# A change to a kernel

A Trainium2 kernel in Tile for eight cores. Each change is traced through the code before it is run; then its result is given, and at the end why.

## The inputs

From the reference program:

~~~python
kernel_name = 'mk_seq_preln_d1_jaxref_r8_f16ede'
~~~

The reference program's inputs, by name, type and shape, before any split over the cores:

~~~text
L0_attn_x: bfloat16 [8, 256, 256]
L0_attn_Wq: bfloat16 [256, 256]
L0_attn_bq: bfloat16 [256]
L0_attn_Wk: bfloat16 [256, 256]
L0_attn_bk: bfloat16 [256]
L0_attn_Wv: bfloat16 [256, 256]
L0_attn_bv: bfloat16 [256]
L0_attn_Wo: bfloat16 [256, 256]
L0_attn_bo: bfloat16 [256]
L0_ffn_router_w: bfloat16 [256, 8]
L0_ffn_w1: bfloat16 [8, 256, 1024]
L0_ffn_w2: bfloat16 [8, 512, 256]
L0_ffn_w_gate: bfloat16 [256, 1024]
L0_ffn_w_up: bfloat16 [256, 1024]
L0_ffn_w_down: bfloat16 [1024, 256]
~~~

## The kernel

This version passes the check below.

~~~python
import concourse.bass as bass
import concourse.tile as tile
from concourse import mybir
from concourse.dve_ops import TENSOR_MUL_SAT
from concourse.kernels.custom_comms.operand import get_peer_info
from concourse.libnrt import ArmIdentity
from concourse.masks import make_identity
AF = mybir.ActivationFunctionType
ALU = mybir.AluOpType
ET = mybir.EngineType
BF = mybir.dt.bfloat16
F16 = mybir.dt.float16
F32 = mybir.dt.float32
I32 = mybir.dt.int32
U32 = mybir.dt.uint32
GROUPS = [list(range(8))]
BIG = 3.0e38
def input_shard_spec():
    return {"L0_attn_x": (("core_a", "core_b", "hbm"), None, None)}
def kernel(tc: tile.TileContext, ins: dict, outs: list) -> None:
    nc = tc.nc
    out = outs[0]
    by_logical = {a.logical: a.pa for a in (ArmIdentity(k, n=128) for k in range(128))}
    x_d = ins["L0_attn_x"]
    with tc.sbuf_pool(name="w", bufs=1) as wp, tc.sbuf_pool(name="a", bufs=1) as ap, tc.sbuf_pool(
        name="t", bufs=3
    ) as tp, tc.psum_pool(name="ps", bufs=1) as ps, tc.manual_schedule(
        engines={ET.PE, ET.Activation, ET.DVE, ET.SP, ET.Pool}
    ):
        xt = ap.tile([128, 2, 256], BF, name="xt")
        wraw = {n: wp.tile([128, 2, 256], BF, name=f"wr_{n}") for n in "kvqo"}
        ball = ap.tile([128, 4, 256], BF, name="ball")
        nc.vector.memset(ball[:].bitcast(F32), 0.0)
        brow = {n: ball[:, i, :] for i, n in enumerate("kqvo")}
        wr = ap.tile([128, 2, 8], BF, name="wr")
        def load_w(n):
            nc.sync.dma_start(out=wraw[n][:], in_=ins[f"L0_attn_W{n}"][:, :].rearrange("(j p) d -> p j d", p=128))
        def load_b(n, eng):
            eng.dma_start(out=brow[n][0:1], in_=ins[f"L0_attn_b{n}"][:].unsqueeze(0))
        def load_k(name, src, nk):
            t = wp.tile([128, nk, src.shape[-1]], BF, name=name)
            nc.sync.dma_start(out=t[:], in_=src.rearrange("(k p) e -> p k e", p=128))
            return t
        nc.sync.dma_start(out=xt[:], in_=x_d[0].rearrange("(j p) d -> p j d", p=128))
        load_w("k")
        load_w("v")
        load_w("q")
        wg = load_k("wg", ins["L0_ffn_w_gate"][:, :], 2)
        load_b("q", nc.sync)
        load_w("o")
        load_b("o", nc.sync)
        nc.sync.dma_start(out=wr[:], in_=ins["L0_ffn_router_w"][:, :].rearrange("(k p) e -> p k e", p=128))
        wu = load_k("wu", ins["L0_ffn_w_up"][:, :], 2)
        w1, w2, wd = [], [], []
        for e in range(8):
            w1.append(load_k(f"w1_{e}", ins["L0_ffn_w1"][e], 2))
            if e == 7:
                w2.append(load_k("w2_6", ins["L0_ffn_w2"][6], 4))
                wd.append(load_k("wd0", ins["L0_ffn_w_down"][0:512, :], 4))
            if e != 6:
                w2.append(load_k(f"w2_{e}", ins["L0_ffn_w2"][e], 4))
        wd.append(load_k("wd1", ins["L0_ffn_w_down"][512:1024, :], 4))
        zb = ap.tile([128, 512], BF, name="zb")
        nc.vector.memset(zb[:].bitcast(F32), 0.0)
        onesb = ap.tile([128, 256], BF, name="onesb")
        nc.vector.memset(onesb[:], 1.0)
        m1 = ap.tile([128, 1], F32, name="m1")
        nc.vector.memset(m1[:], -1.0)
        eps = ap.tile([128, 1], F32, name="eps")
        nc.vector.memset(eps[:], 1e-5)
        nc.scalar.preload_act_table_set("natural_log_exp_and_others")
        nc.vector.memset(ball[32:33, 0:2, :], 1.0)
        for n in "kv":
            load_b(n, nc.gpsimd)
        ident = ap.tile([128, 128], BF, name="ident")
        make_identity(nc, ident[:])
        uinc = ap.tile([128, 256], BF, name="uinc")
        nc.gpsimd.affine_select(uinc[:], onesb[:], pattern=[[1, 256]], compare_op=ALU.is_ge, fill=0.0, base=0, channel_multiplier=-1)
        ustr = ap.tile([128, 128], BF, name="ustr")
        nc.gpsimd.affine_select(ustr[:], onesb[:, 0:128], pattern=[[1, 128]], compare_op=ALU.is_gt, fill=0.0, base=0, channel_multiplier=-1)
        pair = [(0, 2), (1, 3), (6, 7)]
        def bank(where, shape=(128, 2, 256), dt=F32):
            return ps.tile(list(shape), dt, name=f"b{where}")
        def clear(t, n=1):
            for _ in range(n):
                nc.tensor.matmul(t[:].rearrange("p a b -> p (a b)"), lhsT=zb[:, 0:128], rhs=zb[:], start=True, stop=True)
        y5 = bank(5)
        clear(y5, 4)
        wT = {}
        wps = {}
        def transpose_w(n, where):
            wps[n] = bank(where, dt=BF)
            for et in range(2):
                for k in range(2):
                    nc.tensor.transpose(wps[n][:, k, et * 128:(et + 1) * 128], wraw[n][:, et, k * 128:(k + 1) * 128], ident[:])
            wT[n] = wp.tile([128, 2, 256], BF, name=f"wT_{n}")
        def bn(src, tag):
            st = tp.tile([128, 6], F32, name=f"st{tag}")
            nc.vector.bn_stats(st[:], src)
            return st
        def scales(st, tag):
            mv = tp.tile([128, 2], F32, name=f"mv{tag}")
            nc.vector.bn_aggr(mv[:], st[:])
            rs = tp.tile([128, 1], F32, name=f"rs{tag}")
            ln = tp.tile([128, 1], F32, name=f"ln{tag}")
            nc.scalar.activation(ln[:], mv[:, 1:2], AF.Ln, bias=eps[:])
            nc.scalar.activation(rs[:], ln[:], AF.Exp, scale=-0.5)
            return mv, rs
        def stats(src, tag):
            return scales(bn(src, tag), tag)
        def norm(dst, src, mv, rs):
            nc.vector.tensor_scalar(dst, src, mv[:, 0:1], rs[:], ALU.subtract, ALU.mult)
        def tok(j):
            return slice(j * 128, (j + 1) * 128)
        def transpose_tok(src, j, where):
            p_ = bank(where, (128, 2, 128), BF)
            for k in range(2):
                nc.tensor.transpose(p_[:, k, :], src[:, j, k * 128:(k + 1) * 128], ident[:])
            return p_
        xn = ap.tile([128, 2, 256], BF, name="xn")
        xnT = ap.tile([128, 2, 256], BF, name="xnT")
        transpose_w("k", 0)
        transpose_w("v", 2)
        transpose_w("q", 1)
        mr = [stats(xt[:, j, :], "1") for j in range(2)]
        for j in range(2):
            norm(xn[:, j, :], xt[:, j, :], *mr[j])
        xp = [transpose_tok(xn, 0, 7), transpose_tok(xn, 1, 3)]
        nc.scalar.activation(wT["k"][:], wps["k"][:], AF.Copy)
        nc.vector.tensor_copy(xnT[:, :, tok(0)], xp[0][:])
        nc.vector.tensor_copy(wT["q"][:], wps["q"][:])
        nc.vector.tensor_copy(xnT[:, :, tok(1)], xp[1][:])
        nc.scalar.activation(wT["v"][:], wps["v"][:], AF.Copy)
        f32t = lambda name: ap.tile([128, 2, 256], F32, name=name)
        ek, eq, phk, phq = f32t("ek"), f32t("eq"), f32t("phk"), f32t("phq")
        kv = ap.tile([128, 2, 256], BF, name="kv")
        ctx = ap.tile([128, 2, 2, 128], BF, name="ctx")
        x1 = ap.tile([128, 2, 256], F32, name="x1")
        h = ap.tile([128, 2, 256], BF, name="h")
        hT = ap.tile([128, 2, 256], BF, name="hT")
        def proj_tok(n, j, where):
            p_ = bank(where, (128, 256))
            for k in range(2):
                nc.tensor.matmul(p_[:], lhsT=xnT[:, k, tok(j)], rhs=wT[n][:, k, :], start=(k == 0), stop=False)
            nc.tensor.matmul(p_[:], lhsT=onesb[:, 0:128], rhs=brow[n], start=False, stop=True)
            return p_
        def proj_q(j, where):
            p_ = bank(where, (128, 2, 128))
            for et in range(2):
                for k in range(2):
                    nc.tensor.matmul(p_[:, et, :], lhsT=wT["q"][:, k, tok(et)], rhs=xnT[:, k, tok(j)], start=(k == 0), stop=False)
                nc.tensor.matmul(p_[:, et, :], lhsT=brow["q"][:, tok(et)], rhs=onesb[:, 0:128], start=False, stop=True)
            return p_
        def flat(t):
            return t.rearrange("p a b -> p (a b)")
        def exp1(dst, p_):
            nc.scalar.activation(dst, p_, AF.Exp, bias=m1[:])
        def elu1(dst, e_, p_):
            nc.vector.scalar_tensor_tensor(dst, e_, 1.0, p_, ALU.min, ALU.max)
        def cumsum(j, where):
            p_ = bank(where, (128, 2, 128))
            for et in range(2):
                if j:
                    nc.tensor.matmul(p_[:, et, :], lhsT=kv[:, 0, tok(et)], rhs=onesb[:, 0:128], start=True, stop=False)
                nc.tensor.matmul(p_[:, et, :], lhsT=kv[:, j, tok(et)], rhs=uinc[:, 0:128], start=(j == 0), stop=True)
            return p_
        def residual(j, where):
            p_ = bank(where, (128, 256))
            nc.tensor.matmul(p_[:], lhsT=onesb[:, 0:128], rhs=brow["o"], start=True, stop=False)
            nc.tensor.matmul(p_[:], lhsT=ident[:], rhs=xt[:, j, :], start=False, stop=False)
            return p_
        def proj_o(j):
            for k in range(2):
                nc.tensor.matmul(px1[j][:], lhsT=ctx[:, j, k, :], rhs=wT["o"][:, k, :], start=False, stop=(k == 1))
        pk = [proj_tok("k", 0, 6)]
        pv = [proj_tok("v", 0, 4)]
        pq = [proj_q(0, 7)]
        transpose_w("o", 1)
        exp1(ek[:, 0, :], pk[0][:])
        exp1(eq[:, 0, :], flat(pq[0][:]))
        elu1(phk[:, 0, :], ek[:, 0, :], pk[0][:])
        nc.vector.tensor_tensor(kv[:, 0, :], phk[:, 0, :], pv[0][:], ALU.mult)
        elu1(phq[:, 0, :], eq[:, 0, :], flat(pq[0][:]))
        pk.append(proj_tok("k", 1, 0))
        pv.append(proj_tok("v", 1, 2))
        pq.append(proj_q(1, 3))
        pcs = [cumsum(0, 6)]
        exp1(ek[:, 1, :], pk[1][:])
        nc.scalar.activation(wT["o"][:], wps["o"][:], AF.Copy, scale=0.25)
        exp1(eq[:, 1, :], flat(pq[1][:]))
        elu1(phk[:, 1, :], ek[:, 1, :], pk[1][:])
        nc.vector.tensor_tensor(flat(ctx[:, 0]), phq[:, 0, :], flat(pcs[0][:]), ALU.mult)
        px1 = [residual(0, 7), residual(1, 1)]
        proj_o(0)
        nc.vector.tensor_tensor(kv[:, 1, :], phk[:, 1, :], pv[1][:], ALU.mult)
        pcs.append(cumsum(1, 4))
        clear(y5, 3)
        elu1(phq[:, 1, :], eq[:, 1, :], flat(pq[1][:]))
        st = [bn(px1[0][:], "2")]
        nc.vector.tensor_tensor(flat(ctx[:, 1]), phq[:, 1, :], flat(pcs[1][:]), ALU.mult)
        mr = [scales(st[0], "2")]
        proj_o(1)
        nc.scalar.activation(x1[:, 0, :], px1[0][:], AF.Copy)
        st.append(bn(px1[1][:], "2"))
        clear(y5, 4)
        mr.append(scales(st[1], "2"))
        norm(h[:, 0, :], px1[0][:], *mr[0])
        xp = [transpose_tok(h, 0, 6)]
        nc.scalar.activation(hT[:, :, tok(0)], xp[0][:], AF.Copy)
        nc.scalar.preload_act_table_set("silu_and_others")
        clear(y5, 2)
        iota8 = ap.tile([128, 2, 8], F32, name="iota8")
        nc.gpsimd.iota(iota8[:], pattern=[[0, 2], [1, 8]], base=0, channel_multiplier=0, allow_small_or_imprecise_dtypes=True)
        iota = ap.tile([128, 512], F16, name="iota")
        nc.gpsimd.iota(iota[:], pattern=[[1, 512]], base=0, channel_multiplier=0, allow_small_or_imprecise_dtypes=True)
        xall = ap.tile([128, 2, 768], BF, name="xall")
        nc.gpsimd.memset(xall[:, :, 512:768], 0.0)
        parts = [range(1, 4), range(4, 8)]
        every = [[ap.tile([128, len(p), 256], BF, name=f"every{j}{i}") for i, p in enumerate(parts)] for j in range(2)]
        mx = ap.tile([128, 2, 8], F32, name="mx")
        ix = ap.tile([128, 2, 8], U32, name="ix")
        oh = ap.tile([128, 2, 2, 8], F32, name="oh")
        gt = ap.tile([128, 2, 2, 8], F32, name="gt")
        mg = ap.tile([128, 2, 2, 8], BF, name="mg")
        def logits(j, where):
            pl = bank(where, (128, 8))
            for k in range(2):
                nc.tensor.matmul(pl[:], lhsT=hT[:, k, tok(j)], rhs=wr[:, k, :], start=(k == 0), stop=(k == 1))
            return pl
        def top(j, pl):
            nc.vector.max(mx[:, j, :], pl[:])
            nc.vector.max_index(ix[:, j, :], mx[:, j, :], pl[:])
        def one_hot(j):
            ixb = ix[:, j, 0:2].unsqueeze(2).broadcast_to([128, 2, 8])
            nc.vector.tensor_tensor(oh[:, :, j, :], iota8[:], ixb, ALU.is_equal)
            nc.vector.tensor_tensor(gt[:, :, j, :], iota8[:], ixb, ALU.is_gt)
        def masks(j):
            nc.vector.tensor_tensor(mg[:, j, 0, :], oh[:, 0, j, :], oh[:, 1, j, :], ALU.add)
            nc.vector.tensor_tensor(mg[:, j, 1, :], gt[:, 0, j, :], gt[:, 1, j, :], ALU.add)
        acts = ap.tile([128, 8, 256], BF, name="acts")
        def glu_mm(j, m, dst, w, part=range(4)):
            for i in part:
                for k in range(2):
                    c = (m + i) * 128
                    nc.tensor.matmul(dst[:, i, :], lhsT=w[:, k, c:c + 128], rhs=hT[:, k, tok(j)], start=(k == 0), stop=(k == 1))
        def counts(w0, w1):
            pp = bank(w0, (128, 2, 8))
            pc = bank(w1, (1, 2, 8))
            for j in range(2):
                nc.tensor.matmul(pc[:].rearrange("p a b -> p (a b)"), lhsT=onesb[:, 0:1], rhs=mg[:, j].rearrange("p a b -> p (a b)"), start=(j == 0), stop=(j == 1))
            first = True
            for j in range(2):
                mms = [(ustr, mg[:, j, 0, :]), (onesb, mg[:, 0, 1, :]), (onesb, mg[:, 1, 1, :])]
                if j:
                    mms.append((onesb, mg[:, 0, 0, :]))
                for w, r in mms:
                    nc.tensor.matmul(pp[:, j, :], lhsT=w[:, 0:128], rhs=r, start=first, stop=False, skip_group_check=True)
                    first = False
            return pp, pc
        sgs = []
        def glu_silu(g):
            sgs.append(tp.tile([128, 4, 128], BF, name="sgs", bufs=4))
            nc.scalar.activation(sgs[-1][:], g[:], AF.Silu)
        def glu_mul(i, eng, u):
            nc_eng = nc.vector if eng else nc.gpsimd
            nc_eng.tensor_tensor(acts[:, 4 * (i % 2):4 * (i % 2) + 4, tok(i // 2)], sgs[i][:], u, ALU.mult)
        def view4(t):
            return t[:].rearrange("p a b -> p (a b)").rearrange("p (c d) -> p c d", c=4)
        G = [bank(i, (128, 4, 128)) for i in (0, 7)]
        U = [bank(i, (128, 4, 128)) for i in (2, 3)]
        norm(h[:, 1, :], px1[1][:], *mr[1])
        xp.append(transpose_tok(h, 1, 4))
        nc.vector.tensor_copy(hT[:, :, tok(1)], xp[1][:])
        pl0 = logits(0, 3)
        glu_mm(0, 0, G[0], wg)
        pl1 = logits(1, 6)
        top(0, pl0)
        nc.vector.max(mx[:, 1, :], pl1[:])
        one_hot(0)
        nc.vector.max_index(ix[:, 1, :], mx[:, 1, :], pl1[:])
        masks(0)
        one_hot(1)
        masks(1)
        glu_mm(0, 0, U[0], wu)
        glu_mm(0, 4, G[1], wg)
        glu_mm(0, 4, U[1], wu, range(0, 2))
        pp, pc = counts(4, 6)
        glu_mm(0, 4, U[1], wu, range(2, 4))
        dl = ap.tile([128, 2], F32, name="dl")
        nc.vector.tensor_tensor(dl[:], mx[:, :, 0], mx[:, :, 1], ALU.subtract)
        glu_silu(G[0])
        glu_silu(G[1])
        u1 = ap.tile([128, 4, 128], BF, name="u1")
        nc.scalar.activation(u1[:], U[1][:], AF.Copy)
        glu_mul(0, 1, U[0][:])
        nc.scalar.activation(x1[:, 1, :], px1[1][:], AF.Copy)
        th = ap.tile([128, 2], F32, name="th")
        nc.scalar.activation(th[:], dl[:], AF.Tanh, scale=0.5)
        y4 = bank(4)
        ytiles = [y4, y5]
        G.append(bank(0, (128, 4, 128)))
        U.append(view4(y5))
        glu_mm(1, 0, G[2], wg)
        tab = ap.tile([1, 2, 8], I32, name="tab")
        nc.vector.tensor_scalar(tab[:, 0, :], pc[:, 0, :], 1.0, None, ALU.max)
        nc.vector.tensor_copy(tab[:, 1, :], pc[:, 1, :])
        slot = ap.tile([128, 2, 2], F32, name="slot")
        sl = ap.tile([128, 2, 2, 8], F32, name="sl")
        nc.vector.tensor_tensor(sl[:], oh[:], pp[:].unsqueeze(1).broadcast_to([128, 2, 2, 8]), ALU.mult)
        nc.vector.tensor_reduce(slot[:], sl[:], mybir.AxisListType.X, ALU.add)
        P = ap.tile([128, 2, 512], BF, name="P")
        pj = [[ap.tile([128, 512], BF, name=f"pj{j}{c}") for c in range(2)] for j in range(2)]
        for j in range(2):
            for c in range(2):
                nc.vector.tensor_scalar(pj[j][c][:], iota[:], slot[:, c, j:j + 1], None, ALU.is_equal)
            if j:
                nc.vector.tensor_tensor(P[:, j, :], pj[j][0][:], pj[j][1][:], ALU.add)
            else:
                for i in (slice(0, 256), slice(256, 512)):
                    nc.gpsimd.tensor_tensor(P[:, j, i], pj[j][0][:, i], pj[j][1][:, i], ALU.add)
        glu_mul(1, 0, u1[:])
        s12 = ap.tile([128, 2, 2], BF, name="s12")
        nc.vector.tensor_scalar(s12[:, 0, :], th[:], 0.5, 0.5, ALU.mult, ALU.add)
        nc.vector.tensor_scalar(s12[:, 1, :], th[:], -0.5, 0.5, ALU.mult, ALU.add)
        def load(row, eng, lo, hi):
            return nc.values_load_multi_w_load_instructions(
                tab[0:1, row, :], [eng], min_val=lo, max_val=hi,
                skip_runtime_bounds_check_because="counts and offsets of 512 sorted pairs")[1]
        glu_mm(1, 0, U[2], wu)
        glu_silu(G[2])
        G.append(bank(1, (128, 4, 128)))
        U.append(view4(y4))
        glu_mm(1, 4, G[3], wg)
        glu_mm(1, 4, U[3], wu)
        glu_silu(G[3])
        ndv = load(0, ET.DVE, 1, 256)
        odv = load(1, ET.DVE, 0, 512)
        glu_mul(2, 1, U[2])
        glu_mul(3, 1, U[3])
        npl = load(1, ET.Pool, 0, 512)
        nac = load(0, ET.Activation, 1, 256)
        oac = load(1, ET.Activation, 0, 512)
        npe = load(0, ET.PE, 1, 256)
        sh, sa, sd = [], [], []
        for regs, eng, n, pat in ((sh, nc.tensor, npe, lambda v: [(1, v)]), (sa, nc.scalar, nac, lambda v: [(1, v), (256, 2)]),
                                  (sd, nc.vector, ndv, lambda v: [(256, 2), (1, v)])):
            regs += [eng.shape_register(e) for e in range(8)]
            for e in range(0, 8, 4):
                eng.move_shape(regs[e:e + 4], [pat(n[i]) for i in range(e, e + 4)])
        px = [bank(6), bank(7)]
        for i in range(2):
            for k in range(2):
                for j in (1, 0):
                    nc.tensor.matmul(px[i][:, k, :], lhsT=h[:, j, k * 128:(k + 1) * 128], rhs=P[:, j, i * 256:(i + 1) * 256], start=(j == 1), stop=(j == 0))
        nc.scalar.activation(xall[:, :, 0:256], px[0][:], AF.Copy)
        nc.vector.tensor_copy(xall[:, :, 256:512], px[1][:])
        xe, acte = [None] * 8, [None] * 8
        yb = [ap.tile([128, 768], BF, name=f"yb{k}") for k in range(2)]
        def rows_in(e):
            if e == 0:
                xe[e] = xall[:, :, 0:256]
                return
            xe[e] = tp.tile([128, 2, 256], BF, name="xe")
            if e < 2:
                nc.vector.tensor_copy(xe[e][:], xall[:, :, bass.ds(odv[e], 256)])
            else:
                nc.gpsimd.tensor_copy(xe[e][:], xall[:, :, bass.ds(npl[e], 256)])
        turns = [(0, 2), (0, 2), (1, 0), (2, 1), (0, 2), (1, 0), (2, 1), (0, 1)]
        def expert_in(e, part=(0, 2)):
            if acte[e] is None:
                acte[e] = tp.tile([128, 4, 256], BF, name="acte")
            act = acte[e]
            for m in part:
                g, u = (bank(i) for i in pair[turns[e][m // 2]])
                for dst, c0 in ((g, 0), (u, 512)):
                    for i in range(2):
                        for k in range(2):
                            c = c0 + (m + i) * 128
                            nc.tensor.matmul(
                                dst[:, i, :].shape_from_register(sh[e]), lhsT=w1[e][:, k, c:c + 128],
                                rhs=xe[e][:, k, :].shape_from_register(sh[e]), start=(k == 0), stop=(k == 1))
                sg = tp.tile([128, 2, 256], BF, name="sg", bufs=4)
                nc.scalar.activation(sg[:].shape_from_register(sa[e]), g[:].shape_from_register(sa[e]), AF.Silu)
                av, uv, sv = (t.rearrange("p i n -> p n i").shape_from_register(sd[e]) for t in (act[:, m:m + 2, :], u[:], sg[:]))
                nc.vector.custom_op(TENSOR_MUL_SAT, out=av, in0=uv, in1=sv, s0=BIG, s1=-BIG)
        def expert_out(e):
            y = [t[:, 0, :] for t in ytiles]
            def mm(k, m):
                nc.tensor.matmul(y[k].shape_from_register(sh[e]), lhsT=w2[e][:, m, k * 128:(k + 1) * 128],
                                 rhs=acte[e][:, m, :].shape_from_register(sh[e]), start=(m == 0), stop=(m == 3))
            if e == 7:
                for m in range(4):
                    for k in range(2):
                        mm(k, m)
            for k in range(2):
                if e < 7:
                    for m in range(4):
                        mm(k, m)
                if k and (e % 2 or e == 6):
                    nc.vector.tensor_copy(yb[k][:, bass.ds(odv[e], 256)], y[k])
                else:
                    nc.scalar.activation(yb[k][:, bass.ds(oac[e], 256)], y[k], AF.Copy)
        rows_in(0)
        rows_in(1)
        rows_in(2)
        pst = bank(3, (128, 4, 256), BF)
        for s in range(4):
            for j in range(2):
                nc.tensor.transpose(pst[:, s, tok(j)], P[:, j, s * 128:(s + 1) * 128], ident[:])
        ST = ap.tile([128, 4, 256], BF, name="ST")
        sw = ap.tile([128, 4], F32, name="sw")
        ys = ap.tile([128, 4, 256], BF, name="ys")
        nc.scalar.activation(ST[:, 0:2, :], pst[:, 0:2, :], AF.Copy)
        expert_in(0)
        psw = bank(1, (128, 4))
        for s in range(4):
            for i in range(4):
                nc.tensor.matmul(psw[:, s:s + 1], lhsT=pj[i // 2][i % 2][:, s * 128:(s + 1) * 128], rhs=s12[:, i % 2, i // 2:i // 2 + 1],
                                 start=(s == 0 and i == 0), stop=False, skip_group_check=True)
        nc.vector.tensor_copy(sw[:], psw[:])
        nc.vector.tensor_copy(ST[:, 2:4, :], pst[:, 2:4, :])
        pf = []
        def down(i, j, part=range(4)):
            for m in part:
                nc.tensor.matmul(pf[j], lhsT=acts[:, 4 * i + m, tok(j)], rhs=wd[i][:, m, :], start=(i == 0 and m == 0), stop=False, skip_group_check=True)
        def y_rows(i, where):
            for s in (2 * i, 2 * i + 1):
                p_ = bank(where[s % 2], (128, 256), BF)
                for k in range(2):
                    nc.tensor.transpose(p_[:, k * 128:(k + 1) * 128], yb[k][:, s * 128:(s + 1) * 128], ident[:])
                if s % 2:
                    nc.vector.tensor_scalar(ys[:, s, :], p_[:], sw[:, s:s + 1], None, ALU.mult)
                else:
                    nc.scalar.activation(ys[:, s, :], p_[:], AF.Copy, scale=sw[:, s:s + 1])
        def scatter(i, j):
            for s in (2 * i, 2 * i + 1):
                nc.tensor.matmul(pf[j], lhsT=ST[:, s, tok(j)], rhs=ys[:, s, :], start=False, stop=(s == 3), skip_group_check=True)
        for e in range(7):
            if 0 < e < 6:
                rows_in(e + 2)
            if e == 6:
                b6, b7 = bank(6), bank(7)
                pf += [b6[:, 0, :], b7[:, 0, :]]
            if e < 6:
                expert_in(e + 1)
                expert_out(e)
        expert_in(7, [0])
        expert_out(6)
        expert_in(7, [2])
        down(0, 0)
        y_rows(0, (0, 2))
        expert_out(7)
        scatter(0, 0)
        down(0, 1, range(0, 2))
        y_rows(1, (1, 3))
        down(1, 0)
        mine = [ap.tile([128, 256], BF, name=f"mine{j}") for j in range(2)]
        for j in range(2):
            if j:
                down(0, 1, range(2, 4))
                down(1, 1)
                scatter(0, 1)
            scatter(1, j)
            nc.vector.tensor_tensor(mine[j][:], pf[j], x1[:, j, :], ALU.add)
        with tc.collective(replica_groups=GROUPS, shared_outs=[t[:] for j in range(2) for t in every[j]], sems=4) as cc:
            for arm in tc.SwitchCoreId([ET.Pool, ET.SP, ET.Activation], n=128):
                r = arm.logical % 8
                root = by_logical[arm.logical - r]
                if r == 0:
                    cc.wait_entry_barrier(synchronizes=[])
                    for j in range(2):
                        for i, p in enumerate(parts):
                            total = sum(bin(get_peer_info(by_logical[arm.logical + q], root).peer_dma_mask).count("1") for q in p)
                            cc.wait_inc(cc.sems[2 * j + i], total, acquire=[every[j][i][:]])
                    os = [out[:, tok(j), :].rearrange("r p d -> p r d") for j in range(2)]
                    for j in range(2):
                        nc.sync.dma_start(out=os[j][:, 0, :], in_=mine[j][:])
                    for j, o in enumerate(os):
                        for eng, p, t in zip((nc.sync, nc.scalar), parts, every[j]):
                            eng.dma_start(out=o[:, p.start:p.stop, :], in_=t[:])
                else:
                    to = get_peer_info(arm.pa, root)
                    i = 0 if r in parts[0] else 1
                    for j in range(2):
                        cc.remote_dma(every[j][i][:, r - parts[i].start, :], mine[j][:], remote_sem=cc.sems[2 * j + i], pid=to.peer_pid,
                                      routing_id=to.peer_routing_id, dma_engine_mask=to.peer_dma_mask)
~~~

## The check

Each version is built for the chip and then run in the instruction-level simulator with its race detector on. The run must end, and the outputs must be finite and agree with the reference within bounds. A version can fail by a data race, a semaphore race, a deadlock, NaN or inf, wrong values, a read of memory that it has not written, or a refusal by the build. The simulator fills memory that was never written with NaN and refuses most reads of bytes that still belong to an earlier tile. Tile gives a tile its slot at its first write; tiles of one tag take their slots in the order in which the code first writes them, while other ready work may be reordered; a deadlock over slots is found when the kernel is built.

## Change 1, to the kernel above

~~~diff
--- before.py
+++ after.py
@@ -341,12 +341,14 @@
         nac = load(0, ET.Activation, 1, 256)
         oac = load(1, ET.Activation, 0, 512)
         npe = load(0, ET.PE, 1, 256)
-        sh, sa, sd = [], [], []
-        for regs, eng, n, pat in ((sh, nc.tensor, npe, lambda v: [(1, v)]), (sa, nc.scalar, nac, lambda v: [(1, v), (256, 2)]),
-                                  (sd, nc.vector, ndv, lambda v: [(256, 2), (1, v)])):
-            regs += [eng.shape_register(e) for e in range(8)]
-            for e in range(0, 8, 4):
-                eng.move_shape(regs[e:e + 4], [pat(n[i]) for i in range(e, e + 4)])
+        sh, sa, sd, ca, cd = [], [], [], [], []
+        def shapes(regs, eng, n, pat, which=range(8), base=0):
+            regs += [eng.shape_register(base + e) for e in range(len(which))]
+            for i in range(0, len(which), 4):
+                eng.move_shape(regs[i:i + 4], [pat(n[e]) for e in which[i:i + 4]])
+        shapes(sh, nc.tensor, npe, lambda v: [(1, v)])
+        shapes(sa, nc.scalar, nac, lambda v: [(1, v), (256, 2)])
+        shapes(sd, nc.vector, ndv, lambda v: [(256, 2), (1, v)])
         px = [bank(6), bank(7)]
         for i in range(2):
             for k in range(2):
@@ -396,10 +398,15 @@
                 if e < 7:
                     for m in range(4):
                         mm(k, m)
-                if k and (e % 2 or e == 6):
-                    nc.vector.tensor_copy(yb[k][:, bass.ds(odv[e], 256)], y[k])
-                else:
-                    nc.scalar.activation(yb[k][:, bass.ds(oac[e], 256)], y[k], AF.Copy)
+                with tc.tile_critical(done={(done[k], 1): [yb[k], ytiles[k]]}, name=f"yb{e}{k}"):
+                    if k and e in on_dve:
+                        r = cd[on_dve.index(e)]
+                        i = nc.vector.tensor_copy(yb[k][:, bass.ds(odv[e], 256)].shape_from_register(r), y[k].shape_from_register(r))
+                    else:
+                        i = nc.scalar.activation(yb[k][:, bass.ds(oac[e], 256)].shape_from_register(ca[e]), y[k].shape_from_register(ca[e]), AF.Copy)
+                    i.then_inc(done[k], 1)
+        done = [nc.alloc_semaphore(f"done{k}") for k in range(2)]
+        on_dve = [1, 3, 5, 6, 7]
         rows_in(0)
         rows_in(1)
         rows_in(2)
@@ -412,6 +419,7 @@
         ys = ap.tile([128, 4, 256], BF, name="ys")
         nc.scalar.activation(ST[:, 0:2, :], pst[:, 0:2, :], AF.Copy)
         expert_in(0)
+        shapes(ca, nc.scalar, nac, lambda v: [(1, v)], base=8)
         psw = bank(1, (128, 4))
         for s in range(4):
             for i in range(4):
@@ -443,6 +451,8 @@
                 pf += [b6[:, 0, :], b7[:, 0, :]]
             if e < 6:
                 expert_in(e + 1)
+                if e == 0:
+                    shapes(cd, nc.vector, ndv, lambda v: [(1, v)], on_dve, base=8)
                 expert_out(e)
         expert_in(7, [0])
         expert_out(6)
~~~

### Trace

**Step 1. Hunks.**
- Hunk 1 replaces the loop that fills `sh`, `sa`, `sd` with a helper `shapes(regs, eng, n, pat, which, base)`, and adds empty lists `ca`, `cd`.
- Hunk 2 changes the evacuation in `expert_out`. PSUM tiles `y4`/`y5` are copied to `yb[0]`/`yb[1]` with register shapes, inside `tc.tile_critical(done=...)`, each copy incrementing `done[k]`. It allocates two semaphores and sets `on_dve = [1, 3, 5, 6, 7]`.
- Hunk 3 fills `ca` on the Scalar engine after `expert_in(0)`, registers 8 to 15.
- Hunk 4 fills `cd` on the Vector engine at e = 0, registers 8 to 12, before `expert_out(0)`.

**Step 2. The helper against the old loop.** For `sh`, `which=range(8)` and `base=0` give `shape_register(0..7)`. The loop takes i = 0 and 4, with `regs[0:4]` matched to `n[0..3]` and `regs[4:8]` to `n[4..7]`. Patterns and engine order are unchanged, so the three old lists come out identical.

For `cd`, `len(which)` is 5, so registers 8, 9, 10, 11, 12 are taken. At i = 0 the counts are `n[1], n[3], n[5], n[6]`; at i = 4, `regs[4:8]` has one register and `which[4:8]` is `[7]`. Lengths agree. The lookup `cd[on_dve.index(e)]` gives index 0 for e = 1, 2 for e = 5 and 4 for e = 7, each holding its own expert's count.

**Step 3. Are registers and names set before use?** `done` and `on_dve` are assigned after `def expert_out` but before its first call, so the closure finds them. `ca` is filled after `expert_in(0)`, while the first use is `expert_out(0)` in the e = 0 trip. `cd` is filled in that same trip; its first use is e = 1, k = 1. Registers 0 to 7 of `sa` and `sd` are not overwritten, because `base=8` separates them. Whether an engine has 13 or 16 shape registers, and whether keeping `nac` and `ndv` live longer strains register allocation, the Trainium skill does not say. No printed line shows a limit being crossed.

**Step 4. Shape legality.** The target is `yb[k][:, bass.ds(off, 256)]`, one free dim with step 1; the source `t[:, 0, :]` is one free dim of 256 fp32. The pattern `[(1, v)]` matches both, as `sh` does for the matmul output on the same `y[k]`. Scalar and Vector may both read PSUM, and the writes go to SBUF in bf16. A register offset combined with a register shape on one operand is new here; no printed line forbids it. The offset is at most 512, the count at most 256 and `yb` is 768 wide, so the write stays inside.

**Step 5. Does the source hold written data?** `mm` writes `y[k].shape_from_register(sh[e])`, from `load(0, ET.PE, 1, 256)`. `ca` and `cd` come from row 0 of the same `tab`, so n columns are written and the same n are read. The old copy read all 256; the new one reads less.

**Step 6. Are all read columns of `yb` still written?** The old copy spread 256 columns per expert; now only n. Could a hole stay NaN? Row 1 of `tab` is the count of pairs with a smaller expert index, and row 0 is the count raised to at least 1. Two picks for each of 256 tokens give 512 pairs, so the ranges tile columns 0 to 511 with no gap. `y_rows` reads columns `s*128` up to 511 only.

`y_rows(0, ...)` runs before `expert_out(7)` and reads columns 0 to 255. One expert can hold at most 256 tokens, so expert 7 starts at 256 or later; experts 0 to 6 cover everything below. No hole.

**Step 7. An expert with no tokens.** It writes one surplus column at its offset, which is the first column of the next nonempty expert. With counts 60, 0, 70, expert 1 writes column 60 and expert 2 rewrites 60 to 129. If no nonempty expert follows, the offset is 512, which nothing reads. Correctness therefore needs the writes in expert order, across engines for `yb[1]`.

**Step 8. Order of the writes and of the semaphore.** The evacuations of k = 0 are all on Scalar. For k = 1 the engines are Scalar at e = 0, Vector at 1, Scalar at 2, Vector at 3, Scalar at 4, then Vector at 5, 6, 7. Could two engines' increments of `done[1]` meet a wait in the wrong order?

`done={(done[k], 1): [yb[k], ytiles[k]]}` names both tiles the section touches, so later users of either wait on that semaphore. At e = 0 Scalar raises `done[1]` to 1. The four matmuls of expert 1 write `ytiles[1]`, whose last reader is that copy, so they follow value 1. The Vector copy of e = 1 reads those matmuls' result, so it follows them and raises the count to 2. The middle trip, 3 to 4, runs Vector copy, matmul, Scalar copy in the same way; the last takes 7 to 8. Each increment is thus ordered behind the one before, through TensorE as well as through `yb[1]`. The increment sits on the copy itself, which the Trainium skill's PSUM page calls the true completion signal, unlike one on a nop.

The entry wait on the producing matmul is the section's own dependency handling. Its implementation is not printed, so that point rests on Tile.

**Step 9. Readers of `yb` and the PSUM bank.** The transposes in `y_rows(0)` read after seven increments on each semaphore. `expert_out(7)` writes `yb` after its own matmuls, which stand behind those transposes on TensorE. The Trainium skill's TensorE page says matmuls start and complete in program order, so the write cannot overtake the read. `y_rows(1)` needs value 8, produced by e = 7. After each copy, banks 4 and 5 pass to TensorE only through `ytiles[k]` in `done`, so matmul and copy do not share a bank at once.

**Step 10. Deadlock.** A copy waits on matmuls earlier in program order; those wait on the previous copy. `expert_in(e + 1)` comes before `expert_out(e)` and does not touch `yb` or banks 4 and 5. The e = 7 matmuls interleave k = 0 and 1, but of the copies need only those of e = 6, both issued earlier. No cycle appears, and no waits were removed with the old lines.

**Step 11. Weighing.** Counts, columns, registers and order all close. The riskiest new access is the cross-engine write of `yb[1]` with increments of `done[1]` from two engines; the listing `[yb[k], ytiles[k]]` together with the matmul chain through `ytiles[1]` closes it. What stays open is builder behaviour: the number of shape registers, and the offset-plus-shape operand. A semaphore complaint would be the next possibility. The forecast is that the version passes.

Verdict before the run: it passes the check (chance of passing: 73 in 100).

### Result

The version was refused by the build.

~~~text
ValueError: I-767 (InstActivation): outs[0] has shape_register set, so a simulator would take its shape from a compute shape register. bass and the compiler allow that only on ins[0] and outs[0] of a tensor_copy, tensor_scalar, activation or matmul on the Tensor, Scalar or Vector engine. A custom Vector op takes it on both sources if it runs in pairs, or on out, in0 and in1 if its one output has it, its perf modes are off and it has at most two free dimensions. It is never allowed inside an indirect pattern. With an offset in a register, only a custom op whose output has it takes it. Remove the field from that operand
~~~

## Trying a fix

The message names I-767, an InstActivation whose outs[0] has a shape register. The Activation calls that write `yb[k][:, bass.ds(oac[e], 256)].shape_from_register(ca[e])` carry both an offset from `oac` and a shape from `ca`; `expert_out(0)` at k = 0 is likely the one named. The last rule in the message admits a shape beside a register offset only on a custom op whose output has it. Hunk 2 of the change set this off by adding the shapes. Its `tensor_copy` with `odv[e]` and `cd` makes the same slip. A repair has to keep the count, the offset and the copied value. `TENSOR_MUL_SAT` already runs with shapes on all three operands; with `onesb` as `in1` it copies `y[k]`. It is a Vector op, so `cd` has to hold all eight counts before `expert_out(0)`, while `ca`, `on_dve` and `oac` fall away.

~~~diff
--- before.py
+++ after.py
@@ -340,7 +340,6 @@
         npl = load(1, ET.Pool, 0, 512)
         nac = load(0, ET.Activation, 1, 256)
-        oac = load(1, ET.Activation, 0, 512)
         npe = load(0, ET.PE, 1, 256)
-        sh, sa, sd, ca, cd = [], [], [], [], []
+        sh, sa, sd, cd = [], [], [], []
         def shapes(regs, eng, n, pat, which=range(8), base=0):
             regs += [eng.shape_register(base + e) for e in range(len(which))]
@@ -400,12 +399,8 @@
                         mm(k, m)
                 with tc.tile_critical(done={(done[k], 1): [yb[k], ytiles[k]]}, name=f"yb{e}{k}"):
-                    if k and e in on_dve:
-                        r = cd[on_dve.index(e)]
-                        i = nc.vector.tensor_copy(yb[k][:, bass.ds(odv[e], 256)].shape_from_register(r), y[k].shape_from_register(r))
-                    else:
-                        i = nc.scalar.activation(yb[k][:, bass.ds(oac[e], 256)].shape_from_register(ca[e]), y[k].shape_from_register(ca[e]), AF.Copy)
+                    dst, src, one = (t.shape_from_register(cd[e]) for t in (yb[k][:, bass.ds(odv[e], 256)], y[k], onesb[:]))
+                    i = nc.vector.custom_op(TENSOR_MUL_SAT, out=dst, in0=src, in1=one, s0=BIG, s1=-BIG)
                     i.then_inc(done[k], 1)
         done = [nc.alloc_semaphore(f"done{k}") for k in range(2)]
-        on_dve = [1, 3, 5, 6, 7]
         rows_in(0)
         rows_in(1)
@@ -420,5 +415,4 @@
         nc.scalar.activation(ST[:, 0:2, :], pst[:, 0:2, :], AF.Copy)
         expert_in(0)
-        shapes(ca, nc.scalar, nac, lambda v: [(1, v)], base=8)
         psw = bank(1, (128, 4))
         for s in range(4):
@@ -453,5 +447,5 @@
                 expert_in(e + 1)
                 if e == 0:
-                    shapes(cd, nc.vector, ndv, lambda v: [(1, v)], on_dve, base=8)
+                    shapes(cd, nc.vector, ndv, lambda v: [(1, v)], base=8)
                 expert_out(e)
         expert_in(7, [0])
~~~

No activation or `tensor_copy` keeps a shape beside a register offset, and the custom op has one output and one free dimension. Multiplying by one keeps the values, and only `in0` lies in PSUM. All increments of `done[k]` now come from Vector in expert order. New risks are registers 8 to 15 on Vector, a custom op with an odd column count, its perf modes, and a fault in the critical sections that the refusal hid. These leave the result fairly open. Chance of passing: 57 in 100.

The patched version was refused by the build.

~~~text
concourse._compat.FailWithoutRetryException: tile_critical(done=...) section critical_742_yb00 (traced at kernel.py:400): take semaphore done0 from tc.alloc_semaphore(fresh=True) and do not free it
~~~

### A second try, on top of the first

The run shows that the refusal of the shaped activation output is gone and that another fault, which it likely hid, now shows. The new message names section critical_742_yb00, which is `name=f"yb{e}{k}"` at e = 0 and k = 0, the first section traced, and its semaphore done0. Hunk 2 of the change took it with `nc.alloc_semaphore(f"done{k}")`. A section with `done=` hands the waits of later users of `yb[k]` and `ytiles[k]` to Tile, so the message asks for a semaphore that Tile itself supplied, fresh and never freed. The repair is at the one line that allocates both, so done1 is mended with done0. Nothing printed frees either. The name argument is kept, which is likely accepted, since the message prints only `fresh=True`.

~~~diff
--- before.py
+++ after.py
@@ -402,5 +402,5 @@
                     i = nc.vector.custom_op(TENSOR_MUL_SAT, out=dst, in0=src, in1=one, s0=BIG, s1=-BIG)
                     i.then_inc(done[k], 1)
-        done = [nc.alloc_semaphore(f"done{k}") for k in range(2)]
+        done = [tc.alloc_semaphore(f"done{k}", fresh=True) for k in range(2)]
         rows_in(0)
         rows_in(1)
~~~

Both semaphores now come from the call that the message names, and each is raised once per section, eight times in all, by Vector in expert order. The risks left are the signature of the call, whether the 1 in `done=` counts per section, and the late checks on the custom op with one free dimension and a register offset. The data flow itself closes, so a pass is somewhat more likely than not. Chance of passing: 62 in 100.

The patched version passed the check.

The pass confirms that the build takes both semaphores from `tc.alloc_semaphore` with a name, and the custom op with a register offset and shape; it was not run on a chip. The patch cures both faults for the check. It gives up Scalar's share of the evacuation: all sixteen `yb` copies are now on Vector. No run tested the removal of `oac` alone, and increments of `done[1]` from two engines remain untested.

## Why change 1 failed

The first rule comes from the message: beside a register offset, a register shape is taken only by a custom op whose output has it. Before the change the two stood apart: `sg[:].shape_from_register(sa[e])` starts at a static place, and the old `yb` copies had a fixed 256 columns. The second rule is also a message's: a section with `done=` takes its semaphore from `tc.alloc_semaphore(fresh=True)` and does not free it. The kernel before the change had no such section.

On a chip. The build refuses this version, so no program exists and nothing reaches a chip.

The trace in hindsight. Step 4 is where it went wrong. It stated the deciding fact, "A register offset combined with a register shape on one operand is new here", and then let it through with "no printed line forbids it". That closes a question on the absence of a rule. Step 11 listed the operand as open but still forecast a pass.

The printed code gave a warning. The `shape_from_register` operands in the passing kernel start at static places: `dst[:, i, :]`, `xe[e][:, k, :]`, `sg[:]`, `g[:]`, `act[:, m:m + 2, :]`, `u[:]`, `y[k]`, `acte[e][:, m, :]`. Each `bass.ds(odv[e], 256)` or `bass.ds(oac[e], 256)` stands without a register shape. The code alone does not state the prohibition; the message does.

The second fault lay in a line that step 3 looked at only for the time of its assignment. It asked whether `done` was set before use, and step 8 asked who raises it, but neither asked which call had allocated it. Here too the printed code does not state the rule; the message does.

The recounts in steps 2, 6 and 7 hold. In step 8 the count of `done[1]` goes from 3 to 4 at expert 3, by a Vector copy that follows expert 2's Scalar copy; the Scalar copy named there is expert 4's and takes it to 5, which leaves the argument unchanged. That argument, for two engines raising `done[1]`, was not run: in the patched version Vector alone raises both semaphores. Step 3's doubt about register numbers is settled for Vector, where the patched version builds with `sd` on registers 0 to 7 and `cd` on 8 to 15.

To carry over. When a change adds `shape_from_register` to an operand, check whether that operand also has a register offset such as `bass.ds(reg, n)`; by the message only a custom op whose output has that register shape takes both, so a `tensor_copy` or activation does not. When it adds `tc.tile_critical(done=...)`, check that the semaphore comes from `tc.alloc_semaphore` with `fresh=True`.
